# A change to a kernel

A Trainium2 kernel in raw Bass. Each change is traced through the code before it is run; then its result is given, and at the end why.

## The inputs

From the reference program:

~~~python
kernel_name = 'mk_hybrid_d1_jaxref_r8_4eb415'
~~~

The reference program's inputs, by name, type and shape:

~~~text
L0_attn_a_x: float32 [8, 256, 128]
L0_attn_a_gamma: float32 [128]
L0_attn_a_Wq: float32 [128, 1024]
L0_attn_a_Wkv: float32 [128, 128]
L0_attn_a_q_scale: float32 [64]
L0_attn_a_k_scale: float32 [64]
L0_attn_a_null_kv: float32 [2, 2, 64]
L0_attn_a_Wout: float32 [1024, 128]
L0_attn_b_Wq: float32 [128, 128]
L0_attn_b_bq: float32 [128]
L0_attn_b_Wk: float32 [128, 128]
L0_attn_b_bk: float32 [128]
L0_attn_b_Wv: float32 [128, 128]
L0_attn_b_bv: float32 [128]
L0_ffn_gate_w: float32 [8, 128]
L0_ffn_expert_bias: float32 [8]
L0_ffn_w_up: float32 [8, 176, 128]
L0_ffn_w_down: float32 [8, 128, 176]
L0_ffn_shared_w_up: float32 [176, 128]
L0_ffn_shared_w_down: float32 [128, 176]
~~~

## The kernel

This version passes the check below. Parts that the changes do not touch are left out, as marked.

~~~python
from contextlib import ExitStack
import concourse.bass as bass
from concourse import mybir
P = 128
SEQS, SEQ, DIM = 8, 256, 128
TILES = SEQ // P
HEADS, DH = 16, 64
PAIRS = HEADS // 2
NULLS = 2
PREFIX = 64
EXPERTS, HID = 8, 176
REST = HID - P
SIM_SCALE = 8.0
LN_EPS = 1e-5
# ... lines 15 to 18 left out
TAIL = SEQ - KEYS0 - P
# ... lines 20 to 44 left out
class Seq:
    def __init__(self, eng, value, parity):
        self.eng, self.value, self.parity, self.held = eng, value, parity, {}
    def step(self, d):
        return Seq(self.eng, self.value + d, (self.parity + d) % 2)
    def count(self, per, k):
        if isinstance(self.value, int):
            return max(0, per * self.value + k)
        if (per, k) not in self.held:
            self.held[per, k] = self.eng.snap(self.value * per + k)
        return self.held[per, k]
def hybrid_layer(nc, x_in, small_in, split_in, half_in, wq_in, wout_in, sdn_in, bsel_in, out, phases="AFBG"):
    ctx = ExitStack()
    with ctx:
        def sb(name, shape, dt=F32):
            return ctx.enter_context(nc.sbuf_tensor(name, shape, dt))
# ... lines 61 to 77 left out
        s_bn = sem("bn")
# ... lines 79 to 82 left out
        s_down = sem("down")
# ... lines 84 to 88 left out
        s_hq = sem("hq")
# ... lines 90 to 97 left out
        s_ln_rstd = sem("ln_rstd")
        s_ln_stats = sem("ln_stats")
        s_ln_ve = sem("ln_ve")
# ... lines 101 to 115 left out
        s_neghalf = sem("neghalf")
        s_normed = sem("normed")
# ... lines 118 to 140 left out
        s_s0 = sem("s0")
# ... lines 142 to 144 left out
        s_sq_shared = sem("sq_shared")
# ... lines 146 to 150 left out
        s_up = sem("up")
        s_wq_parts = sem("wq_parts")
        s_x_done = sem("x_done")
        s_xs = sem("xs")
        s_xsT = sem("xsT")
        s_xsT_psum = sem("xsT_psum")
        s_yT = sem("yT")
        s_yT_psum = sem("yT_psum")
        s_y_psum = sem("y_psum")
        s_zeros = sem("zeros")
        def alone(eng, seq):
            if not isinstance(seq.value, int):
                eng.nop(nofuse=True)
# ... lines 164 to 174 left out
        sdn = sb("sdn", [P, 2, DIM])
        bsel_w = sb("bsel_w", [P, PAIRS, P])
        bsel = sb("bsel", [P, PAIRS, P], F32R)
        neghalf = sb("neghalf", [P, 4])
# ... lines 179 to 192 left out
        def hf(name):
            return field(half, HALF_AT, name)
        ident = sm("ident")
        dsel = sm("dsel").rearrange("p (c m) -> p c m", c=PAIRS)
# ... lines 197 to 205 stand in the diff
        nT_lo = sb("nT_lo", [P, NULLS + 2 * GAP], F32R)
        kv = sb("kv", [P, 2, BLOCKS, 2 * DH])
        ksq = sb("ksq", [P, BLOCKS, DH])
# ... lines 209 to 230 left out
        yT_sb = sb("yT_sb", [P, SEQ])
# ... lines 232 to 237 left out
        top_at = sb("top_at", [P, TILES, 8], U32)
        chosen = sb("chosen", [P, 2, TILES, EXPERTS])
        gate_w = sb("gate_w", [P, 2, TILES, EXPERTS])
# ... lines 241 to 249 stand in the diff
        smax = sb("smax", [P, TILES])
        nmax = sb("nmax", [P, TILES])
        prob = qf[:, 0:3, :].rearrange("p a b -> p (a b)").rearrange("p (a b) -> p a b", a=2)
# ... lines 253 to 257 left out
        S1, O, DEN, M0, M1, FIN = banks[2:8]
        block = ctx.enter_context(nc.Block())
        @block.sync
        def _(sp):
# ... lines 262 to 275 left out
            sp.dma_start(sdn[:], sdn_in).then_inc(s_load_sdn, 16)
            done_before = {"A": 0, "F": SEQS, "B": 2 * SEQS, "G": 3 * SEQS}[phases[-1]]
            for b in range(SEQS):
                sp.wait_ge(s_x_done, done_before + b + 1)
                sp.dma_start(ov[b], x_all[:, TILES * b:TILES * (b + 1), :]).then_inc(s_stored, 16)
            sp.wait_ge(s_stored, 16 * SEQS)
        def x_of(seq):
            return x_all[:, bass.ds(seq.value * TILES, TILES), :]
# ... lines 284 to 302 stand in the diff
            nc.gpsimd.memset(nT_lo[:].bitcast(F32), 0.0).then_inc(s_zeros, 1)
            nc.gpsimd.memset(rn2[:].bitcast(F32), 0.0).then_inc(s_zeros, 1)
            nc.gpsimd.memset(rd2[:].bitcast(F32), 0.0).then_inc(s_zeros, 1)
            nc.gpsimd.memset(neghalf[:], -0.5).then_inc(s_neghalf, 1)
            pool.wait_ge(s_neghalf, 1)
            def k_norm(seq):
                pool.wait_ge(s_kss, seq.count(1, 1))
                nc.gpsimd.tensor_tensor(krn[:], kss[:], neghalf[:, 0:BLOCKS], ALU.pow).then_inc(s_krn, 1)
            def attend(seq, nxt, norm):
                for c in range(PAIRS):
# ... lines 313 to 330 left out
                    if norm and c == 3:
                        pool_rstd(pool, seq.step(2), 2, 1, LN_EPS)
                    if norm and c == 5:
                        pool_rstd(pool, seq.step(2), 2, 2, LN_EPS)
            first = Seq(pool, 0, 0)
            pool_rstd(pool, first, 2, 1, LN_EPS)
            pool_rstd(pool, first, 2, 2, LN_EPS)
            pool_rstd(pool, first.step(1), 2, 1, LN_EPS)
            k_norm(first)
            pool_rstd(pool, first.step(1), 2, 2, LN_EPS)
            attend(first, True, True)
            with pool.Fori(0, 2) as i:
# ... lines 343 to 347 left out
            def experts_phase(n):
                def norm(seq):
                    pool_rstd(pool, seq, 1, (2 + 2 * n) * SEQS + 1, LN_EPS)
                def scale_inputs(seq):
                    pool.wait_ge(s_gate_w, seq.count(1, n * SEQS + 1))
                    pool.wait_ge(s_xsT_psum, seq.count(2, 2 * n * SEQS))
                    for t in range(TILES):
                        x_bc = normed[:, seq.parity, t, :].unsqueeze(1).to_broadcast([P, EXPERTS, DIM])
                        w_bc = gate_w[:, seq.parity, t, :].unsqueeze(2).to_broadcast([P, EXPERTS, DIM])
# ... lines 357 to 378 stand in the diff
                causal_phase()
            if "G" in phases:
                experts_phase(1)
        @block.vector
        def _(dve):
# ... lines 384 to 402 stand in the diff
            dve.wait_ge(s_load_x[0], 16)
            s0 = Seq(dve, 0, 0)
            def x_in_a(seq):
                return lambda t: x_tile(seq, t)
            def half_norm(seq, which):
                return lambda t: normed[:, seq.parity, which * TILES + t, :]
            def norm1(seq):
                norm_stats(x_in_a(seq), seq, 2, 1)
            def norm2(seq):
                dve.wait_ge(s_nT_psum, seq.count(1, -1))
                norm_apply(x_in_a(seq), half_norm(seq, 0), seq, 2, 1)
                dve.wait_ge(s_normed, seq.count(2, 1))
                norm_stats(half_norm(seq, 0), seq, 2, 2)
            def norm3(seq):
                norm_apply(half_norm(seq, 0), half_norm(seq, 1), seq, 2, 2)
# ... lines 418 to 422 left out
            ts(wq[:], wq[:], sm("gamma"), None, ALU.mult).then_inc(dve_prep, 1)
            tt(qk_scale[:], sm("qs"), sm("ks"), ALU.mult).then_inc(dve_prep, 1)
            tt(bound[:], sm("qs_row"), sm("ks_row"), ALU.mult).then_inc(dve_prep, 1)
            dve.wait_ge(dve_prep, 3)
            nc.vector.tensor_copy(wq_hi[:], wq[:]).then_inc(dve_prep, 1)
            ts(qk_scale[:], qk_scale[:], SIM_SCALE, None, ALU.mult).then_inc(s_qk_scale, 1)
# ... lines 429 to 432 left out
            tt(wq_lo[:], wq[:], wq_hi[:].bitcast(F32), ALU.subtract).then_inc(s_wq_parts, 1)
            tt(split_lo[:], split_w[:], split_hi[:].bitcast(F32), ALU.subtract).then_inc(s_split_parts, 1)
            ts(bound_max[:], bound_max[:], -SIM_SCALE, EXP_ROOM, ALU.mult, ALU.add).then_inc(dve_prep, 1)
            dve.wait_ge(dve_prep, 7)
            ts(shift[:], bound_max[:], 0.0, None, ALU.min).then_inc(s_shift, 1)
# ... lines 438 to 443 left out
            def nT_low(seq):
# ... lines 445 to 448 left out
                tt(lo, M0[:].rearrange("p (k w) -> p k w", k=2), hi, ALU.subtract).then_inc(s_nT_lo, 1)
            def kv_take(seq):
# ... lines 451 to 453 left out
                nc.vector.tensor_copy(kv[:, par, 1:, :], M1[:, P:3 * P].rearrange("p (a b) -> p a b", a=2))
                tt(kv[:, par, 0, :], M1[:, 0:P], sm("nullpad"), ALU.add).then_inc(s_kv_chain, 1)
                dve.wait_ge(s_kv_chain, seq.count(3, 1))
                k = kv[:, par, :, 0:DH]
                tt(ksq[:], k, k, ALU.mult).then_inc(s_kv_chain, 1)
                dve.wait_ge(s_kv_chain, seq.count(3, 2))
                nc.vector.tensor_reduce(kss[:], ksq[:], AX.X, ALU.add).then_inc(s_kv_chain, 1)
                dve.wait_ge(s_kv_chain, seq.count(3, 3))
                ts(kss[:], kss[:], 1e-24, None, ALU.max).then_inc(s_kss, 1)
            def k_scale(seq):
# ... lines 464 to 467 left out
                tt(kn[:].rearrange("p a (b c) -> p a b c", b=2), k, r, ALU.mult).then_inc(s_kn, 1)
            def k_low(seq):
                dve.wait_ge(s_k_hi, seq.count(1, 1))
                par = seq.parity
                tt(k_lo[:, par], M1[:, 0:3 * P].rearrange("p (a b) -> p a b", a=3), k_hi[:, par].bitcast(F32),
                        ALU.subtract).then_inc(s_k_lo, 1)
            def q_sums(seq):
                dve.wait_ge(s_qss_psum, seq.count(1, 1))
                nc.vector.tensor_copy(qss_sb[:], M1[:, 0:SEQ]).then_inc(s_qss, 1)
            def q_rsqrt(seq):
                s, y, t1 = nw[:, 0], nw[:, 1], nw[:, 2]
                dve.wait_ge(s_qssT_psum, seq.count(1, 1))
                for t in range(TILES):
                    got = M0[:, t * P:(t + 1) * P].rearrange("p (g r) -> p g r", g=4)[:, :, 0:4]
                    got = got.rearrange("p g (u h) -> p h u g", u=2)
                    last = ts(s[:, t].rearrange("p (h u g) -> p h u g", h=2, u=2), got, 1e-24, None, ALU.max)
                last.then_inc(s_rsqrt_chain, 1)
                dve.wait_ge(s_rsqrt_chain, seq.count(13, 1))
                ts(t1.bitcast(I32), s.bitcast(I32), 1, None, ALU.logical_shift_right).then_inc(s_rsqrt_chain, 1)
                dve.wait_ge(s_rsqrt_chain, seq.count(13, 2))
                ts(y.bitcast(I32), t1.bitcast(I32), -1.0, float(0x5F3759DF), ALU.mult, ALU.add).then_inc(s_rsqrt_chain, 1)
                dve.wait_ge(s_rsqrt_chain, seq.count(13, 3))
                for step in range(3):
                    nc.vector.scalar_tensor_tensor(t1, y, -0.5, y, op0=ALU.mult, op1=ALU.mult).then_inc(s_rsqrt_chain, 1)
                    dve.wait_ge(s_rsqrt_chain, seq.count(13, 4 + 3 * step))
                    tt(t1, t1, s, ALU.mult).then_inc(s_rsqrt_chain, 1)
                    dve.wait_ge(s_rsqrt_chain, seq.count(13, 5 + 3 * step))
                    nc.vector.scalar_tensor_tensor(y, t1, 1.5, y, op0=ALU.add, op1=ALU.mult).then_inc(s_rsqrt_chain, 1)
# ... lines 496 to 498 left out
                tt(rn2[:, :, DH:DH + HEADS], y, rn2[:, :, 0:HEADS].bitcast(F32), ALU.subtract).then_inc(s_rn2, 1)
            def q_norm(seq, k):
                src = (M0, M1)[k % 2]
                dve.wait_ge(s_q_bc, seq.count(4, k + 1))
                q = qf[:, 2 * k:2 * k + 2, :]
                tt(q, q, src[:].rearrange("p (a b) -> p a b", a=2), ALU.mult).then_inc(s_qn, 1)
            def q_low(seq, k):
                dve.wait_ge(s_q_hi, seq.count(4, k + 1))
                par, c = seq.parity, slice(2 * k, 2 * k + 2)
                for h in range(2):
                    own, other = slice(DH * h, DH * h + DH), slice(DH - DH * h, 2 * DH - DH * h)
                    last = tt(q2[other, par, c, h, :], qf[own, c, :], q2[own, par, c, h, :].bitcast(F32), ALU.subtract)
                last.then_inc(s_q_lo, 1)
            def den_take(seq):
                dve.wait_ge(s_attended, seq.count(PAIRS, PAIRS))
                nc.vector.tensor_copy(den_sb[:], DEN[:, 0:SEQ])
                dve.wait_ge(s_o_sb, seq.count(4, 4))
                o = o_sb[:, seq.parity, :, SEQ - TAIL:SEQ]
                tail = DEN[:, SEQ:SEQ + PAIRS * TAIL].rearrange("p (a b) -> p a b", a=PAIRS)
                tt(o, o, tail, ALU.add).then_inc(s_den_sb, 1)
            def den_invert(seq):
                dve.wait_ge(s_denT_psum, seq.count(1, 1))
                nc.vector.tensor_copy(
                    den4[:], FIN[:, 0:SEQ].rearrange("p (t g r) -> p t g r", t=TILES, g=4)[:, :, :, 0:PAIRS]).then_inc(s_den_chain, 1)
                dve.wait_ge(s_den_chain, seq.count(4, 1))
                d = den4[:].rearrange("p t g r -> p t (g r)")
                tt(dent[:], d[:, :, 0:HEADS], d[:, :, HEADS:2 * HEADS], ALU.add).then_inc(s_den_chain, 1)
# ... lines 526 to 530 left out
                tt(rd2[:, :, DH:DH + HEADS], rd[:], rd2[:, :, 0:HEADS].bitcast(F32), ALU.subtract).then_inc(s_rd2, 1)
            def o_norm(seq, k):
                dve.wait_ge(s_o_bc, seq.count(4, k + 1))
                o = o_sb[:, seq.parity, 2 * k:2 * k + 2, :]
                tt(o, o, FIN[:].rearrange("p (a b) -> p a b", a=2), ALU.mult).then_inc(s_on, 1)
            def add_y(seq):
                dve.wait_ge(s_y_psum, seq.count(1, 1))
                tt(x_of(seq), x_of(seq), FIN[:, SEQ:2 * SEQ].rearrange("p (t d) -> p t d", t=TILES), ALU.add).then_inc(s_x_done, 1)
# ... lines 539 to 543 left out
            def attend(seq, prev, nxt, norm):
                n, p, far = seq.step(1), seq.step(-1), seq.step(2)
                for c in range(PAIRS):
                    if c == 0 and prev:
# ... lines 548 to 552 left out
                    if c == 1 and prev:
# ... lines 554 to 558 left out
                    if c == 3 and norm:
                        norm1(far)
                    if c == 3 and prev:
# ... lines 562 to 564 left out
                    if c == 4 and prev:
# ... lines 566 to 568 left out
                    if c == 5 and norm:
                        norm2(far)
                    if c == 5 and prev:
                        o_norm(p, 2)
                    if c == 6 and prev:
                        o_norm(p, 3)
                    if c == 6 and norm:
                        norm3(far)
# ... lines 577 to 580 left out
                if prev:
# ... lines 582 to 594 left out
            with dve.Fori(0, 2) as i:
# ... lines 596 to 605 left out
            add_y(last)
            def experts_phase(n):
                off = n * SEQS
# ... lines 609 to 620 stand in the diff
                    tt(tT_lo[:, seq.parity], M0[:, 0:SEQ], tT_hi[:, seq.parity].bitcast(F32), ALU.subtract).then_inc(s_tT_lo, 1)
                def choose(seq):
                    s = shifted(seq, off)
                    dve.wait_ge(s_tanh, s.count(1, 1))
                    ts(score[:], th[:], 0.5, 0.5, ALU.mult, ALU.add).then_inc(s_gate_chain, 1)
                    dve.wait_ge(s_gate_chain, s.count(6, 1))
                    tt(biased[:], score[:], sm("ebias").rearrange("p (t e) -> p t e", t=TILES), ALU.add).then_inc(s_gate_chain, 1)
# ... lines 628 to 639 left out
                    for j in range(2):
                        last = tt(chosen[:, j], top_at[:, :, j:j + 1].to_broadcast([P, TILES, EXPERTS]), io, ALU.is_equal)
                    last.then_inc(s_gate_chain, 1)
                    dve.wait_ge(s_gate_chain, s.count(6, 5))
                    tt(chosen[:, 0], chosen[:, 0], chosen[:, 1], ALU.add).then_inc(s_gate_chain, 1)
                    dve.wait_ge(s_gate_chain, s.count(6, 6))
                    tt(gate_w[:, seq.parity], score[:], chosen[:, 0], ALU.mult).then_inc(s_gate_w, 1)
                def squares(seq, us):
                    s = shifted(seq, off)
# ... lines 649 to 670 stand in the diff
                    nc.vector.tensor_copy(half[:], half_w[:]).then_inc(s_half_ready, 1)
                low(s0)
                choose(s0)
                x_norm(s0.step(1))
# ... lines 675 to 680 stand in the diff
                def x_norm(seq):
                    l = shifted(seq, 2 * SEQS)
                    src = lambda t: x_tile(seq, t)
                    norm_stats(src, l, 1, 1 + SEQS)
                    norm_apply(src, lambda t: normed[:, seq.parity, t, :], l, 1, 1 + SEQS)
                def low(seq):
                    s = shifted(seq, SEQS)
                    dve.wait_ge(s_tT_hi, s.count(1, 1))
                    tt(tT_lo[:, seq.parity], M0[:, 0:SEQ], tT_hi[:, seq.parity].bitcast(F32), ALU.subtract).then_inc(s_tT_lo, 1)
                def kv_bias(seq):
                    par = seq.parity
                    dve.wait_ge(s_b_qk, seq.count(1, 1))
                    ts(kT[:, par], M1[:, 0:SEQ], sm("bk"), None, ALU.add).then_inc(s_b_kT, 1)
                    dve.wait_ge(s_b_v, seq.count(1, 1))
                    bv = sm("bv").unsqueeze(1).to_broadcast([P, TILES, DIM])
                    tt(vb[:, par], S1[:, 0:SEQ].rearrange("p (t d) -> p t d", t=TILES), bv, ALU.add).then_inc(s_b_vb, 1)
                def maxima(seq):
# ... lines 698 to 702 left out
                    ts(nmax[:], smax[:], -CAUSAL_SCALE, None, ALU.mult).then_inc(s_b_nmax, 1)
                def add(seq):
                    dve.wait_ge(s_b_exp, seq.count(1, 1))
                    dve.wait_ge(s_x_done, seq.count(1, 2 * SEQS))
                    nc.vector.reciprocal(rsum[:], psums[:, seq.parity]).then_inc(s_rsum_chain, 1)
                    dve.wait_ge(s_rsum_chain, seq.count(1, 1))
                    dve.wait_ge(s_b_z, seq.count(1, 1))
                    for t in range(TILES):
# ... lines 711 to 721 stand in the diff
                s0 = Seq(dve, 0, 0)
                x_norm(s0)
                low(s0)
                x_norm(s0.step(1))
# ... lines 726 to 728 left out
                over_sequences(dve, body)
            if "F" in phases:
                dve.wait_ge(s_x_done, SEQS)
                experts_phase(0)
            if "B" in phases:
                dve.wait_ge(s_x_done, 2 * SEQS)
                causal_phase()
            if "G" in phases:
                dve.wait_ge(s_x_done, 3 * SEQS)
                experts_phase(1)
        @block.scalar
        def _(act):
            activate = nc.scalar.activation
            def nT_high(seq):
# ... lines 743 to 745 left out
                nc.scalar.copy(hi, M0[:].rearrange("p (k w) -> p k w", k=2)).then_inc(s_nT_hi, 1)
            def q_take(seq, k):
                src = (M0, M1, M0, M0)[k]
                act.wait_ge(s_q_psum, seq.count(4, k + 1))
                pair = slice(2 * k, 2 * k + 2)
                q = src[:].rearrange("p (a b) -> p a b", a=2)
# ... lines 752 to 756 left out
            def k_high(seq):
                act.wait_ge(s_kT_psum, seq.count(1, 1))
                act.wait_ge(s_attended, seq.count(PAIRS, -PAIRS))
                nc.scalar.copy(k_hi[:, seq.parity], M1[:, 0:3 * P].rearrange("p (a b) -> p a b", a=3)).then_inc(s_k_hi, 1)
            def rn_take(seq):
                act.wait_ge(s_rn2T_psum, seq.count(1, 1))
                act.wait_ge(s_q_bc, seq.count(4, 0))
                nc.scalar.copy(rn2T[:], M1[:, 0:SEQ]).then_inc(s_rn2T, 1)
            def q_high(seq, k):
                act.wait_ge(s_qn, seq.count(4, k + 1))
                par, c = seq.parity, slice(2 * k, 2 * k + 2)
                for h in range(2):
                    own = slice(DH * h, DH * h + DH)
                    last = nc.scalar.copy(q2[own, par, c, h, :], qf[own, c, :])
                last.then_inc(s_q_hi, 1)
            def rd_take(seq):
                act.wait_ge(s_rd2T_psum, seq.count(1, 1))
                nc.scalar.copy(rd2T[:], FIN[:, SEQ:2 * SEQ]).then_inc(s_rd2T, 1)
            def y_take(seq):
                act.wait_ge(s_yT_psum, seq.count(1, 1))
                nc.scalar.copy(yT_sb[:], FIN[:, 0:SEQ]).then_inc(s_yT, 1)
            def o_take(seq, k):
                act.wait_ge(s_attended, seq.count(PAIRS, 2 * k + 2))
                nc.scalar.copy(o_sb[:, seq.parity, 2 * k:2 * k + 2, :], O[:].rearrange("p (a b) -> p a b", a=2)).then_inc(s_o_sb, 1)
            def attend(seq, prev, nxt):
                n, p = seq.step(1), seq.step(-1)
                for c in range(PAIRS):
# ... lines 784 to 811 left out
                    if prev and c == 2:
                        rd_take(p)
                    if prev and c == 7:
                        y_take(p)
# ... lines 816 to 832 left out
            with act.Fori(0, 2) as i:
# ... lines 834 to 840 left out
            y_take(last)
            def experts_phase(n):
                off = n * SEQS
                def shifted(seq, by):
                    return Seq(act, seq.value + by, seq.parity)
# ... lines 846 to 852 stand in the diff
                    act.wait_ge(s_logits, s.count(1, 1))
# ... lines 854 to 867 stand in the diff
                        act.wait_ge(s_up, s.count(7, u + 1))
                        src = (S0[0], S0[1], S1, O)[u % 4][:].rearrange("p (a b) -> p a b", a=2)
                        if u:
                            act.wait_ge(s_hq, s.count(6, u - 6))
                            activate(hr[:, 2 * u - 2:2 * u, :], src, ACT.Relu).then_inc(s_relu, 1)
# ... lines 873 to 893 stand in the diff
                    act.wait_ge(s_tT_psum, s.count(1, 1))
                    act.wait_ge(s_b_v, seq.count(1, -1))
                    nc.scalar.copy(tT_hi[:, seq.parity], M0[:, 0:SEQ]).then_inc(s_tT_hi, 1)
# ... lines 897 to 905 left out
                                        accum_out=psums[:, par, t:t + 1])
                    last.then_inc(s_b_exp, 1)
                def probT_take(seq):
# ... lines 909 to 921 stand in the diff
                high(s0.step(1))
                q_bias(s0)
                exps(s0)
                over_sequences(act, body)
# ... lines 926 to 932 left out
        def _(pe):
            def mm(out_, lhsT, rhs, start=True, stop=True):
                return nc.tensor.matmul(out_, lhsT, rhs, start=start, stop=stop, skip_group_check=True)
            def mm3(out_, l_hi, l_lo, r_hi, r_lo, start=True, stop=True):
                mm(out_, l_lo, r_hi, start, False)
                mm(out_, l_hi, r_lo, False, False)
                return mm(out_, l_hi, r_hi, False, stop)
            def transpose_norms(seq):
                pe.wait_ge(s_normed, seq.count(2, 2))
                pe.wait_ge(s_qn, seq.count(4, -1))
                for t in range(2 * TILES):
                    last = nc.tensor.transpose(M0[:, t * P:(t + 1) * P], normed[:, seq.parity, t, :], ident)
                last.then_inc(s_nT_psum, 1)
            def project_kv(seq):
                pe.wait_ge(s_nT_lo, seq.count(1, 1))
                pe.wait_ge(s_qn, seq.count(4, 0))
                for b in range(BLOCKS):
                    cols = slice(b * P, (b + 1) * P)
                    last = mm3(M1[:, cols], nT_hi[:, cols], nT_lo[:, cols], hi_of("wkv"), lo_of("wkv"))
                last.then_inc(s_kv_psum, 1)
            def project_q(seq, k):
                dst = (M0, M1, M0, M0)[k]
# ... lines 955 to 960 left out
                rows = slice(NULLS + GAP, NULLS + GAP + SEQ)
                for j in range(2):
                    c = slice((2 * k + j) * P, (2 * k + j + 1) * P)
                    last = mm3(dst[:, j * SEQ:(j + 1) * SEQ], wq_hi[:, c], wq_lo[:, c], nT_hi[:, rows], nT_lo[:, rows])
                last.then_inc(s_q_psum, 1)
            def transpose_k(seq):
                pe.wait_ge(s_kn, seq.count(1, 1))
                pe.wait_ge(s_q_taken, seq.count(4, 2))
                for b in range(BLOCKS):
                    last = nc.tensor.transpose(M1[:, b * P:(b + 1) * P], kn[:, b, :], ident)
                last.then_inc(s_kT_psum, 1)
            def q_squares(seq):
                pe.wait_ge(s_q_taken, seq.count(4, 4))
                pe.wait_ge(s_k_lo, seq.count(1, 1))
                for c in range(PAIRS):
                    g = c % 4
                    last = mm(M1[32 * g:32 * g + 32, 0:SEQ], ssel[:, c // 4, :], qsq[:, c, :], c < 4, c >= 4)
# ... lines 978 to 983 left out
            def transpose_rn(seq):
                pe.wait_ge(s_rn2, seq.count(1, 1))
                for t in range(TILES):
                    last = nc.tensor.transpose(M1[:, t * P:(t + 1) * P], rn2[:, t, :].bitcast(F32), ident)
                last.then_inc(s_rn2T_psum, 1)
            def spread_rn(seq, k):
# ... lines 990 to 992 left out
                for j in range(2):
                    last = mm((M0, M1)[k % 2][:, j * SEQ:(j + 1) * SEQ], bsel[:, 2 * k + j, :], rn2T[:])
                last.then_inc(s_q_bc, 1)
            def sims0(seq, c):
                par = seq.parity
                pe.wait_ge(s_q_lo, seq.count(4, c // 2 + 1))
                for h in range(2):
                    dst = S0[c % 2][:, h * SEQ:(h + 1) * SEQ]
                    mm(dst, k_lo[:, par, 0, :], q2[:, par, c, h, :], True, False)
                    last = mm(dst, k_hi[:, par, 0, :], q2[:, par, c, h, :], False, True)
                last.then_inc(s_s0, 1)
            def sims1(seq, c):
# ... lines 1005 to 1007 left out
                for h in range(2):
                    dst = S1[:, h * Q1:(h + 1) * Q1]
                    mm(dst, k_lo[:, par, 1, :], q2[:, par, c, h, SEQ - Q1:], True, False)
                    last = mm(dst, k_hi[:, par, 1, :], q2[:, par, c, h, SEQ - Q1:], False, True)
                if c == 0:
                    pe.wait_ge(s_q_lo, seq.count(4, 4))
                    ends = q2[:, par].rearrange("p c h q -> p (c h) q")[:, :, SEQ - TAIL:]
                    dst = S1[:, 320:320 + HEADS * TAIL]
                    mm(dst, k_lo[:, par, 2, :], ends, True, False)
                    last = mm(dst, k_hi[:, par, 2, :], ends, False, True)
# ... lines 1018 to 1063 left out
            def project_out(seq):
                pe.wait_ge(s_on, seq.count(4, 4))
                for c in range(PAIRS):
                    last = mm(FIN[:, 0:SEQ], wout[:, c, :], o_sb[:, seq.parity, c, :], c == 0, c == PAIRS - 1)
                last.then_inc(s_yT_psum, 1)
            def transpose_y(seq):
                pe.wait_ge(s_yT, seq.count(1, 1))
                for t in range(TILES):
                    last = nc.tensor.transpose(FIN[:, SEQ + t * P:SEQ + (t + 1) * P], yT_sb[:, t * P:(t + 1) * P], ident)
                last.then_inc(s_y_psum, 1)
            def attend(seq, prev, nxt):
# ... lines 1075 to 1077 left out
                for c in range(PAIRS):
# ... lines 1079 to 1101 left out
                    if prev:
# ... lines 1103 to 1116 left out
                if prev:
# ... lines 1118 to 1136 left out
            with pe.Fori(0, 2) as i:
# ... lines 1138 to 1149 left out
            def transpose_norm(seq, signals_before, ln_before):
                s = Seq(pe, seq.value + signals_before, seq.parity)
                pe.wait_ge(s_normed, Seq(pe, seq.value + ln_before, 0).count(1, 1))
                for t in range(TILES):
                    last = nc.tensor.transpose(M0[:, t * P:(t + 1) * P], normed[:, seq.parity, t, :], ident)
                last.then_inc(s_tT_psum, 1)
            def experts_phase(n):
                off = n * SEQS
                def shifted(seq, by):
                    return Seq(pe, seq.value + by, seq.parity)
                def norms(seq):
                    pe.wait_ge(s_tanh, shifted(seq, off).count(1, 0))
                    transpose_norm(seq, n * 2 * SEQS, (2 + 2 * n) * SEQS)
                def gate(seq):
                    s = shifted(seq, n * 2 * SEQS)
                    pe.wait_ge(s_tT_lo, s.count(1, 1))
                    for t in range(TILES):
                        cols = slice(t * P, (t + 1) * P)
                        last = mm3(M0[:, SEQ + t * EXPERTS:SEQ + (t + 1) * EXPERTS], tT_hi[:, seq.parity, cols],
                                   tT_lo[:, seq.parity, cols], hi_of("gate"), lo_of("gate"))
# ... lines 1170 to 1183 stand in the diff
                sup_hi = hi_of("sup").rearrange("p (k m) -> p k m", k=2)
                sup_lo = lo_of("sup").rearrange("p (k m) -> p k m", k=2)
                def up(seq, us):
                    s = shifted(seq, off)
                    par = seq.parity
                    for u in us:
                        dst = (S0[0], S0[1], S1, O)[u % 4]
                        pe.wait_ge(s_relu, s.count(7, u - 3 if u >= 4 else u - 2 if u < 3 else -3))
                        if u == 0:
                            pe.wait_ge(s_xsT, s.count(2, 2))
                        for j in range(2):
                            cols = slice(j * SEQ, (j + 1) * SEQ)
                            if 1 <= u <= 4:
                                e = 2 * u - 2 + j
                                last = mm(dst[:, cols], wup[:, e, :], xsT[:, par, e, :])
                            elif u:
                                for h in range(2):
                                    e = 4 * (u - 5) + 2 * j + h
                                    last = mm(dst[DH * h:DH * h + DH, cols], wup_rest[:, e, :], xsT[:, par, e, :])
                            else:
                                last = mm3(dst[:, cols], sup_hi[:, j, :], sup_lo[:, j, :], tT_hi[:, par], tT_lo[:, par])
                        last.then_inc(s_up, 1)
                def down(seq):
                    s = shifted(seq, off)
# ... lines 1208 to 1229 stand in the diff
                norms(s0.step(1))
                gate(s0.step(1))
                if n == 0:
                    pe.wait_ge(s_half_ready, 1)
# ... lines 1234 to 1239 stand in the diff
                    transpose_norm(seq, SEQS, 3 * SEQS)
                def project(seq):
                    par = seq.parity
# ... lines 1243 to 1245 left out
                    for dst, w in ((S0[0], "wqb"), (M1, "wkb")):
                        last = mm3(dst[:, 0:SEQ], hi_of(w), lo_of(w), tT_hi[:, par], tT_lo[:, par])
                    last.then_inc(s_b_qk, 1)
                    pe.wait_ge(s_b_vb, seq.count(1, 0))
                    for t in range(TILES):
                        cols = slice(t * P, (t + 1) * P)
                        last = mm3(S1[:, cols], tT_hi[:, par, cols], tT_lo[:, par, cols], hi_of("wvb"), lo_of("wvb"))
                    last.then_inc(s_b_v, 1)
                def scores(seq):
# ... lines 1255 to 1258 left out
                    mm(O[:, 0:P], hf("identb"), hf("maskb"), True, False)
                    mm(O[:, 0:P], qT[:, par, 0:P], kT[:, par, 0:P], False, True)
                    mm(O[:, P:3 * P], qT[:, par, P:], kT[:, par, :], True, False)
                    mm(O[:, 2 * P:3 * P], hf("identb"), hf("maskb"), False, True).then_inc(s_b_s, 1)
                def attend_causal(seq):
# ... lines 1264 to 1266 left out
                    for k in range(3):
                        last = nc.tensor.transpose(DEN[:, k * P:(k + 1) * P], prob[:, par, k * P:(k + 1) * P], ident)
                    last.then_inc(s_b_pT, 1)
                def weigh(seq):
                    par = seq.parity
                    pe.wait_ge(s_b_probT, seq.count(1, 1))
                    pe.wait_ge(s_b_vb, seq.count(1, 1))
                    pe.wait_ge(s_x_done, seq.count(1, 2 * SEQS))
# ... lines 1275 to 1287 stand in the diff
                norms(s0)
                norms(s0.step(1))
                project(s0)
                scores(s0)
                over_sequences(pe, body)
# ... lines 1293 to 1298 left out
def pack(inputs):
# ... lines 1300 to 1350 left out
    half = {
        "wup": upT[:, :, :P].reshape(P, -1), "wup_rest": up_rest.reshape(P, -1),
        "wdn": dnT[:P].reshape(P, -1), "wdn_rest": dn_rest.reshape(P, -1),
        "identb": np.eye(P, dtype=np.float32),
# ... lines 1355 to 1358 left out
    return {
# ... lines 1360 to 1363 left out
        "sdn": np.ascontiguousarray(rows_to(arr("L0_ffn_shared_w_down").T, 2 * P).reshape(2, P, DIM).transpose(1, 0, 2)),
# ... lines 1365 to 1377 left out
~~~

## The check

Each version is built for the chip and then run in the instruction-level simulator with its race detector on. The run must end, and the outputs must be finite and agree with the reference within bounds. A version can fail by a data race, a semaphore race, a deadlock, NaN or inf, wrong values, a read of memory that it has not written, or a refusal by the build. The simulator fills memory that was never written with NaN and refuses most reads of bytes that still belong to an earlier tile.

## Change 1, to the kernel above

~~~diff
--- before.py
+++ after.py
@@ -197,9 +197,9 @@
         dsel2 = sm("dsel2").rearrange("p (c m) -> p c m", c=PAIRS)
         ssel = sm("ssel").rearrange("p (u m) -> p u m", u=2)
         stats = sb("stats", [P, TILES, 6])
-        mv = sb("mv", [P, TILES, 2])
-        ve = sb("ve", [P, TILES])
-        rstd = sb("rstd", [P, TILES])
+        mv = sb("mv", [P, 2, TILES, 2])
+        ve = sb("ve", [P, 2, TILES])
+        rstd = sb("rstd", [P, 2, TILES])
         normed = sb("normed", [P, 2, 2 * TILES, DIM])
         GAP = SEQ + P - NULLS
         nT_hi = sb("nT_hi", [P, NULLS + 2 * GAP], F32R)
@@ -241,9 +241,9 @@
         xs = sb("xs", [P, TILES, EXPERTS, DIM], BF16)
         xsT = sb("xsT", [P, 2, EXPERTS, SEQ], BF16)
         hr = sb("hr", [P, 12, SEQ], BF16)
-        hq = sb("hq", [P, 12, SEQ], BF16)
+        hq = sb("hq", [P, 2, 12, SEQ], BF16)
         sr = sb("sr", [P, 2, SEQ])
-        sq2 = sb("sq2", [P, 2, SEQ])
+        sq2 = sb("sq2", [P, 2, 2, SEQ])
         qT = qsq[:, 0:2, :]
         kT = qsq[:, 2:4, :]
         vb = qsq[:, 4:6, :].rearrange("p a (t d) -> p a t d", t=TILES)
@@ -284,19 +284,19 @@
         def x_tile(seq, t):
             return x_all[:, bass.ds(seq.value * TILES + t, 1), :].rearrange("p a d -> p (a d)")
         def over_sequences(eng, body):
-            body(Seq(eng, 0, 0), True, True)
+            body(Seq(eng, 0, 0), False, 3)
             with eng.Fori(0, 2) as i:
                 for h in range(1, 3):
-                    body(Seq(eng, i * 2 + h, h % 2), True, True)
-            body(Seq(eng, SEQS - 3, 1), True, True)
-            body(Seq(eng, SEQS - 2, 0), False, True)
-            body(Seq(eng, SEQS - 1, 1), False, False)
+                    body(Seq(eng, i * 2 + h, h % 2), True, 3)
+            body(Seq(eng, SEQS - 3, 1), True, 2)
+            body(Seq(eng, SEQS - 2, 0), True, 1)
+            body(Seq(eng, SEQS - 1, 1), True, 0)
         def pool_rstd(pool, seq, per, k, eps):
             pool.wait_ge(s_ln_stats, seq.count(per, k))
             alone(pool, seq)
-            nc.gpsimd.tensor_scalar(ve[:], mv[:, :, 1], eps, 1.0, ALU.add, ALU.mult).then_inc(s_ln_ve, 1)
+            nc.gpsimd.tensor_scalar(ve[:, seq.parity], mv[:, seq.parity, :, 1], eps, 1.0, ALU.add, ALU.mult).then_inc(s_ln_ve, 1)
             pool.wait_ge(s_ln_ve, seq.count(per, k))
-            nc.gpsimd.tensor_tensor(rstd[:], ve[:], neghalf[:, 0:TILES], ALU.pow).then_inc(s_ln_rstd, 1)
+            nc.gpsimd.tensor_tensor(rstd[:, seq.parity], ve[:, seq.parity], neghalf[:, 0:TILES], ALU.pow).then_inc(s_ln_rstd, 1)
         @block.gpsimd
         def _(pool):
             nc.gpsimd.memset(nT_hi[:].bitcast(F32), 0.0).then_inc(s_zeros, 1)
@@ -357,22 +357,24 @@
                         nc.gpsimd.tensor_tensor(xs[:, t], x_bc, w_bc, ALU.mult).then_inc(s_xs, 1)
                 def shared_square(seq):
                     pool.wait_ge(s_relu, seq.count(7, 7 * n * SEQS + 1))
-                    pool.wait_ge(s_down, seq.count(1, n * SEQS))
-                    nc.gpsimd.tensor_tensor(sq2[:], sr[:], sr[:], ALU.mult).then_inc(s_sq_shared, 1)
-                def body(s, far, near):
-                    if far:
-                        norm(s.step(2))
+                    pool.wait_ge(s_down, seq.count(1, n * SEQS - 1))
+                    nc.gpsimd.tensor_tensor(sq2[:, seq.parity], sr[:], sr[:], ALU.mult).then_inc(s_sq_shared, 1)
+                def body(s, prev, ahead):
                     shared_square(s)
-                    if near:
-                        scale_inputs(s.step(1))
+                    if ahead >= 3:
+                        norm(s.step(3))
+                    if ahead >= 2:
+                        scale_inputs(s.step(2))
                 first = Seq(pool, 0, 0)
-                norm(first)
-                norm(first.step(1))
-                scale_inputs(first)
+                for d in range(3):
+                    norm(first.step(d))
+                for d in range(2):
+                    scale_inputs(first.step(d))
                 over_sequences(pool, body)
             def causal_phase():
-                with pool.Fori(0, SEQS) as i:
-                    pool_rstd(pool, Seq(pool, i, 0), 1, 3 * SEQS + 1, LN_EPS)
+                with pool.Fori(0, SEQS // 2) as i:
+                    for h in range(2):
+                        pool_rstd(pool, Seq(pool, i * 2 + h, h), 1, 3 * SEQS + 1, LN_EPS)
             if "F" in phases:
                 experts_phase(0)
             if "B" in phases:
@@ -384,19 +386,19 @@
             tt = nc.vector.tensor_tensor
             ts = nc.vector.tensor_scalar
             def norm_stats(src, seq, per, k):
-                dve.wait_ge(s_ln_rstd, seq.count(per, k - 1))
+                dve.wait_ge(s_ln_stats, seq.count(per, k - 1))
                 for t in range(TILES):
                     last = nc.vector.bn_stats(stats[:, t, :], src(t))
                 last.then_inc(s_bn, 1)
                 dve.wait_ge(s_bn, seq.count(per, k))
                 alone(dve, seq)
                 for t in range(TILES):
-                    last = nc.vector.bn_aggr(mv[:, t, :], stats[:, t, :])
+                    last = nc.vector.bn_aggr(mv[:, seq.parity, t, :], stats[:, t, :])
                 last.then_inc(s_ln_stats, 1)
             def norm_apply(src, dst, seq, per, k):
                 dve.wait_ge(s_ln_rstd, seq.count(per, k))
                 for t in range(TILES):
-                    last = ts(dst(t), src(t), mv[:, t, 0:1], rstd[:, t:t + 1], ALU.subtract, ALU.mult)
+                    last = ts(dst(t), src(t), mv[:, seq.parity, t, 0:1], rstd[:, seq.parity, t:t + 1], ALU.subtract, ALU.mult)
                 last.then_inc(s_normed, 1)
                 return last
             dve.wait_ge(s_load_small, 16)
@@ -609,12 +611,11 @@
                 lnb = (1 if n == 0 else 3) * SEQS
                 def shifted(seq, by):
                     return Seq(dve, seq.value + by, seq.parity)
+                def x_stats(seq):
+                    norm_stats(lambda t: x_tile(seq, t), shifted(seq, lnb), 1, 1 + SEQS)
                 def x_norm(seq):
                     dve.wait_ge(s_xs, shifted(seq, off).count(2, -2))
-                    l = shifted(seq, lnb)
-                    src = lambda t: x_tile(seq, t)
-                    norm_stats(src, l, 1, 1 + SEQS)
-                    norm_apply(src, lambda t: normed[:, seq.parity, t, :], l, 1, 1 + SEQS)
+                    norm_apply(lambda t: x_tile(seq, t), lambda t: normed[:, seq.parity, t, :], shifted(seq, lnb), 1, 1 + SEQS)
                 def low(seq):
                     s = shifted(seq, n * 2 * SEQS)
                     dve.wait_ge(s_tT_hi, s.count(1, 1))
@@ -649,22 +650,28 @@
                     for u in us:
                         dve.wait_ge(s_relu, s.count(7, u + 1))
                         if u == 1:
-                            dve.wait_ge(s_down, s.count(1, 0))
+                            dve.wait_ge(s_down, s.count(1, -1))
                         h = hr[:, 2 * u - 2:2 * u, :]
-                        tt(hq[:, 2 * u - 2:2 * u, :], h, h, ALU.mult).then_inc(s_hq, 1)
+                        tt(hq[:, seq.parity, 2 * u - 2:2 * u, :], h, h, ALU.mult).then_inc(s_hq, 1)
                 def add(seq):
-                    s = shifted(seq, off)
-                    dve.wait_ge(s_down, s.count(1, 1))
-                    tt(x_of(seq), x_of(seq), FIN[:, 0:SEQ].rearrange("p (t d) -> p t d", t=TILES), ALU.add).then_inc(s_x_done, 1)
-                def body(s, far, near):
-                    if far:
+                    s = shifted(seq, SEQS + off)
+                    dve.wait_ge(s_y_psum, s.count(1, 1))
+                    tt(x_of(seq), x_of(seq), FIN[:, SEQ:2 * SEQ].rearrange("p (t d) -> p t d", t=TILES), ALU.add).then_inc(s_x_done, 1)
+                def body(s, prev, ahead):
+                    if ahead >= 2:
                         x_norm(s.step(2))
-                    squares(s, range(1, 7))
-                    if far:
+                    if ahead >= 3:
+                        x_stats(s.step(3))
+                    if ahead >= 2:
                         low(s.step(2))
                         choose(s.step(2))
-                    add(s)
+                    squares(s, range(1, 5))
+                    if prev:
+                        add(s.step(-1))
+                    squares(s, range(5, 7))
                 s0 = Seq(dve, 0, 0)
+                for d in range(3):
+                    x_stats(s0.step(d))
                 x_norm(s0)
                 if n == 0:
                     dve.wait_ge(s_load_half, 16)
@@ -675,6 +682,7 @@
                 low(s0.step(1))
                 choose(s0.step(1))
                 over_sequences(dve, body)
+                add(s0.step(SEQS - 1))
             def causal_phase():
                 def shifted(seq, by):
                     return Seq(dve, seq.value + by, seq.parity)
@@ -711,11 +719,11 @@
                         last = nc.vector.scalar_tensor_tensor(x_tile(seq, t), FIN[:, t * P:(t + 1) * P], rsum[:, t:t + 1],
                                                               x_tile(seq, t), op0=ALU.mult, op1=ALU.add)
                     last.then_inc(s_x_done, 1)
-                def body(s, far, near):
-                    if far:
+                def body(s, prev, ahead):
+                    if ahead >= 2:
                         x_norm(s.step(2))
                         low(s.step(2))
-                    if near:
+                    if ahead >= 1:
                         kv_bias(s.step(1))
                         maxima(s.step(1))
                     add(s)
@@ -846,7 +854,7 @@
                 def high(seq):
                     s = shifted(seq, n * 2 * SEQS)
                     act.wait_ge(s_tT_psum, s.count(1, 1))
-                    act.wait_ge(s_up, shifted(seq, off).count(7, -7))
+                    act.wait_ge(s_up, shifted(seq, off).count(7, -13))
                     nc.scalar.copy(tT_hi[:, seq.parity], M0[:, 0:SEQ]).then_inc(s_tT_hi, 1)
                 def tanh(seq):
                     s = shifted(seq, off)
@@ -854,14 +862,13 @@
                     act.wait_ge(s_gate_w, s.count(1, 0))
                     activate(th[:], M0[:, SEQ:SEQ + TILES * EXPERTS].rearrange("p (t e) -> p t e", t=TILES), ACT.Tanh,
                                   scale=0.5).then_inc(s_tanh, 1)
-                def xsT_take(seq):
+                def xsT_take(seq, k):
                     s = shifted(seq, off)
-                    for k, src in ((0, M1), (1, DEN)):
-                        act.wait_ge(s_xsT_psum, s.count(2, k + 1))
-                        if k == 0:
-                            act.wait_ge(s_up, s.count(7, -7))
-                        nc.scalar.copy(xsT[:, seq.parity, 4 * k:4 * k + 4, :],
-                                            src[:].bitcast(BF16).rearrange("p (e q) -> p e q", e=4)).then_inc(s_xsT, 1)
+                    act.wait_ge(s_xsT_psum, s.count(2, k + 1))
+                    if k == 0:
+                        act.wait_ge(s_up, s.count(7, -7))
+                    nc.scalar.copy(xsT[:, seq.parity, 4 * k:4 * k + 4, :],
+                                   (M1, DEN)[k][:].bitcast(BF16).rearrange("p (e q) -> p e q", e=4)).then_inc(s_xsT, 1)
                 def relus(seq, us):
                     s = shifted(seq, off)
                     for u in us:
@@ -873,21 +880,32 @@
                         else:
                             act.wait_ge(s_sq_shared, s.count(1, 0))
                             activate(sr[:], src, ACT.Relu).then_inc(s_relu, 1)
-                def body(s, far, near):
-                    relus(s, range(7))
-                    if far:
+                def y_take(seq):
+                    act.wait_ge(s_down, shifted(seq, off).count(1, 1))
+                    nc.scalar.copy(yT_sb[:], FIN[:, 0:SEQ]).then_inc(s_yT, 1)
+                def body(s, prev, ahead):
+                    relus(s, [0])
+                    if ahead >= 2:
                         high(s.step(2))
-                    if near:
-                        xsT_take(s.step(1))
-                    if far:
+                    if ahead >= 1:
+                        xsT_take(s.step(1), 0)
+                    if ahead >= 2:
                         tanh(s.step(2))
+                    if ahead >= 1:
+                        xsT_take(s.step(1), 1)
+                    relus(s, range(1, 4))
+                    if prev:
+                        y_take(s.step(-1))
+                    relus(s, range(4, 7))
                 s0 = Seq(act, 0, 0)
                 high(s0)
                 tanh(s0)
                 high(s0.step(1))
                 tanh(s0.step(1))
-                xsT_take(s0)
+                xsT_take(s0, 0)
+                xsT_take(s0, 1)
                 over_sequences(act, body)
+                y_take(s0.step(SEQS - 1))
             def causal_phase():
                 def high(seq):
                     s = Seq(act, seq.value + SEQS, seq.parity)
@@ -909,13 +927,13 @@
                     act.wait_ge(s_b_pT, seq.count(1, 1))
                     act.wait_ge(s_b_z, seq.count(1, 0))
                     nc.scalar.copy(probT[:], DEN[:, 0:3 * P]).then_inc(s_b_probT, 1)
-                def body(s, far, near):
-                    if far:
+                def body(s, prev, ahead):
+                    if ahead >= 2:
                         high(s.step(2))
-                    if near:
+                    if ahead >= 1:
                         q_bias(s.step(1))
                     probT_take(s)
-                    if near:
+                    if ahead >= 1:
                         exps(s.step(1))
                 s0 = Seq(act, 0, 0)
                 high(s0)
@@ -1170,14 +1188,15 @@
                     last.then_inc(s_logits, 1)
                 def transpose_xs(seq):
                     s = shifted(seq, off)
-                    pe.wait_ge(s_xs, s.count(2, 2))
                     pe.wait_ge(s_xsT, s.count(2, 0))
-                    for k, dst in ((0, M1), (1, DEN)):
-                        d = dst[:].bitcast(BF16).rearrange("p (e q) -> p e q", e=4)
-                        for e in range(4):
-                            for t in range(TILES):
+                    for t in range(TILES):
+                        pe.wait_ge(s_xs, s.count(2, t + 1))
+                        for k, dst in ((0, M1), (1, DEN)):
+                            d = dst[:].bitcast(BF16).rearrange("p (e q) -> p e q", e=4)
+                            for e in range(4):
                                 last = nc.tensor.transpose(d[:, e, t * P:(t + 1) * P], xs[:, t, 4 * k + e, :], hf("identb"))
-                        last.then_inc(s_xsT_psum, 1)
+                            if t == TILES - 1:
+                                last.then_inc(s_xsT_psum, 1)
                 wup = hf("wup").rearrange("p (e m) -> p e m", e=EXPERTS)
                 wup_rest = hf("wup_rest").rearrange("p (e m) -> p e m", e=EXPERTS)
                 wdn = half[:, HALF_AT["wdn"][0]:HALF_AT["wdn_rest"][1]].rearrange("p (u m) -> p u m", u=12)
@@ -1208,22 +1227,28 @@
                     pe.wait_ge(s_hq, s.count(6, 6))
                     pe.wait_ge(s_x_done, s.count(1, (1 + n) * SEQS))
                     pe.wait_ge(s_sq_shared, s.count(1, 1))
-                    for t in range(TILES):
-                        dst, cols = FIN[:, t * P:(t + 1) * P], slice(t * P, (t + 1) * P)
-                        for u in range(12):
-                            mm(dst, hq[:, u, cols], wdn[:, u, :], u == 0, False)
-                        for j in range(2):
-                            last = mm(dst, sq2[:, j, cols], sdn[:, j, :], False, j == 1)
+                    for u in range(12):
+                        mm(FIN[:, 0:SEQ], wdn[:, u, :], hq[:, seq.parity, u, :], u == 0, False)
+                    for j in range(2):
+                        last = mm(FIN[:, 0:SEQ], sdn[:, j, :], sq2[:, seq.parity, j, :], False, j == 1)
                     last.then_inc(s_down, 1)
-                def body(s, far, near):
-                    up(s, range(7))
-                    if far:
+                def y_rows(seq):
+                    transpose_y(shifted(seq, SEQS + off))
+                def body(s, prev, ahead):
+                    up(s, [0])
+                    if ahead >= 2:
                         norms(s.step(2))
-                    if near:
+                    if ahead >= 1:
                         transpose_xs(s.step(1))
-                    if far:
+                    if ahead >= 2:
                         gate(s.step(2))
-                    down(s)
+                    up(s, range(1, 4))
+                    if prev:
+                        down(s.step(-1))
+                    up(s, range(4, 6))
+                    if prev:
+                        y_rows(s.step(-1))
+                    up(s, [6])
                 s0 = Seq(pe, 0, 0)
                 norms(s0)
                 gate(s0)
@@ -1234,6 +1259,8 @@
                     pe.wait_ge(s_load_sdn, 16)
                 transpose_xs(s0)
                 over_sequences(pe, body)
+                down(s0.step(SEQS - 1))
+                y_rows(s0.step(SEQS - 1))
             def causal_phase():
                 def norms(seq):
                     pe.wait_ge(s_tT_lo, Seq(pe, seq.value + SEQS, 0).count(1, 0))
@@ -1275,13 +1302,13 @@
                     mm(FIN[:, 0:P], probT[:, 0:P], vb[:, par, 0, :])
                     mm(FIN[:, P:2 * P], probT[:, P:2 * P], vb[:, par, 0, :], True, False)
                     mm(FIN[:, P:2 * P], probT[:, 2 * P:], vb[:, par, 1, :], False, True).then_inc(s_b_z, 1)
-                def body(s, far, near):
-                    if far:
+                def body(s, prev, ahead):
+                    if ahead >= 2:
                         norms(s.step(2))
-                    if near:
+                    if ahead >= 1:
                         project(s.step(1))
                     attend_causal(s)
-                    if near:
+                    if ahead >= 1:
                         scores(s.step(1))
                     weigh(s)
                 s0 = Seq(pe, 0, 0)
~~~

### Trace

1. The hunks, in order.
- `mv`, `ve`, `rstd` gain a parity axis of 2.
- `hq` and `sq2` gain a parity axis.
- `over_sequences` passes `prev, ahead`; `pool_rstd` indexes by `seq.parity`.
- Pool experts: `s_down` wait relaxed to -1; `norm` runs three ahead, `scale_inputs` two ahead, with prologues of 3 and 2. The causal Pool loop is split by parity.
- DVE `norm_stats`: the wait moves from `s_ln_rstd` to `s_ln_stats`; `norm_apply` is indexed by parity.
- DVE experts: `x_stats` split from `x_norm`; `add` now reads `FIN[:, SEQ:2 * SEQ]` on `s_y_psum`; the prologue has three `x_stats`; a final `add` follows. The causal body is renamed.
- ACT: `high` waits -13; `xsT_take` is split by k; `y_take` is added, with body and epilogue.
- PE: `transpose_xs` goes t-outer; `down` is transposed; `y_rows`, body and epilogue are new; causal flags renamed.

2. Shapes. `mv[:, seq.parity, :, 1]` is [P, TILES], as are `ve[:, seq.parity]` and `neghalf[:, 0:TILES]`. `mv[:, seq.parity, t, 0:1]` and `rstd[:, seq.parity, t:t + 1]` are [P, 1] pointer scalars in fp32, one dtype, as the Trainium skill's VectorE page asks. Growth is 6 KiB for `hq` (12·256·2 bytes) and 2 KiB for `sq2`, plus a few bytes. The allocations are partly left out, so no total can be formed.

3. Does phase A survive the moved wait in `norm_stats`? For one sequence, `norm1` writes `mv[par]` (k=1). `norm2` runs `norm_apply`, which waits `s_ln_rstd >= count(2, 1)`, so Pool has read `mv[par]` and finished the power. It then waits `s_normed >= count(2, 1)` before stats k=2 overwrite `mv[par]`. `norm3` waits for rstd k=2 before the next sequence in the printed loop order. The wait on `s_ln_rstd` inside `norm_apply` does the work that the old line did. This closes for the printed steady state; the DVE prologue of A is left out.

4. The experts' steady state. `body(s)` runs `x_norm(s.step(2))` and then `x_stats(s.step(3))`. For s=0: apply 2 (slot 0), then stats 3 (slot 1). Slot 1 last held sequence 1. If `x_norm(1)` has been issued earlier, its wait on `s_ln_rstd` covers Pool's read of slot 1. For s=4: apply 6 in slot 0, stats 7 in slot 1, whose holder 5 was applied in body 3. For s=5, `ahead` is 2, and apply 7 happens with no stats. So the steady state never has more than two sequences between stats and apply, and two slots suffice there.

5. The experts' prologue on DVE, with real numbers:
`for d in range(3): x_stats(s0.step(d))`, and only then `x_norm(s0)`.
`s0.step(d)` gives parities 0, 1, 0, and `shifted` keeps the parity. `bn_aggr` therefore writes slot 0 for sequence 0, slot 1 for sequence 1, and slot 0 again for sequence 2. `mv` was declared `[P, 2, TILES, 2]`, so sequence 2 lands on the bytes of sequence 0.
Question: is Pool's read of sequence 0 ordered before the third write? Pool's first `norm` reads `mv[:, 0, :, 1]` after `s_ln_stats >= count(1, 2 * SEQS + 1)` with value 0 and n=0, that is 17. DVE's stats for sequence 2 use `shifted` value 2+8=10, per=1, k=9: the waits are `s_ln_stats >= 18` and `s_bn >= 19`. Both semaphores are raised by DVE itself (`last.then_inc(s_ln_stats, 1)`, `last.then_inc(s_bn, 1)`). The removed line waited `s_ln_rstd >= 18`, which would have needed Pool's work on the first two sequences. No `s_ln_rstd`, `s_ln_ve` or other Pool semaphore is waited on by DVE between its three stats.
The Pool read of `mv[:, 0]` for sequence 0 and the DVE `bn_aggr` write of `mv[:, 0]` for sequence 2 are unordered. The engines run in parallel and synchronise only through semaphores, as the Trainium skill's architecture page says.

6. Does something earlier on DVE order it anyway? On entry DVE waits `s_x_done >= SEQS`, which concerns phase A and precedes stats 0. `alone` on DVE does nothing here, because `seq.value` is an int. The suspicion stands.
A second effect: `x_norm(s0)` then takes its mean from `mv[:, 0, t, 0:1]`, which by DVE's program order holds sequence 2. Its `rstd[:, 0]` is also open: `s_ln_rstd >= 17` lets DVE read while Pool's `norm(first.step(2))` writes `rstd[:, 0]`, since that norm needs only `s_ln_stats >= 19`, already raised before `x_norm(s0)`. That is a second unordered pair, and the mean would be wrong on every schedule.

7. The down path. PE `down(s-1)` writes `FIN[:, 0:SEQ]` from bf16 `wdn[:, u, :]` ([P, 128]) and 256 columns of `hq`, then fp32 `sdn` with `sq2`; the output is 256 fp32, inside one bank. Its `s_x_done` wait, 8 + seq for n=0 and 24 + seq for n=1, puts the previous sequence's DVE read before it. ACT `y_take` waits `s_down`; `transpose_y` waits `s_yT`; `add` waits `s_y_psum`. Both counters carry 8 from phase A, matched by `shifted(seq, SEQS + off)` on PE and DVE. FIN's users are therefore chained PE, ACT, PE, DVE. The transposes clear bits, but the accumulation in the lower half is finished. This closes.

8. Slots of `hq` and `sq2`. `squares(s)` waits `s_down` at count -1, so `down(s-2)`, the last reader of that parity, is done. `shared_square` has the same form. This holds.

9. `high(s+2)` waits `s_up >= 7(s+2) - 13 = 7s + 1`: `up` 0 of s has finished reading `tT_hi[par]`. `up` waits for `xsT` on u=0, and PE runs its matmuls in program order. This closes.

10. Cycle check of body s. PE's `down(s-1)` needs the squares of s-1 (DVE's previous body), and ACT's `y_take` comes after relu 3, which needs `up` 3, issued before `down`. `up` 5 needs relu 2; `y_rows` needs `y_take`; `up` 6 follows. DVE's `add(s-1)` follows squares 1 to 4, which need `up` 4, issued ahead of `y_rows`. No cycle shows.

11. `transpose_xs` waits `s_xs` at `t + 1` per tile and signals each bank at the last t, so the first tile's transposes run early into M1 and DEN. These are guarded by `s_xsT` at `count(2, 0)`. The causal Pool loop gives counts 25 to 32, parity matching DVE's `seq.parity`. Both are in order.

12. Weighing. The prologue fault is met on every schedule on entering phase F: three statistics are taken before the first apply into two slots, and the wait that held DVE back for Pool is gone. The race detector is on, and the conflicting pair (Pool's read of `mv[:, 0]`, DVE's third `bn_aggr`) lies before any output of that phase. Wrong means would follow if the run went on, but the unordered access comes first. The forecast is a data race.

Verdict before the run: it fails with a data race (chance of passing: 3 in 100).

### Result

The version failed with a data race.

~~~text
RaceCondition: Single-core race (core 0)
WRITE(mv) without proper synchronization with prior op READ(mv) which is Pool instruction #251, but this WRITE is only synchronized with Pool instructions through #250.
Prior Instruction I-500 :  PL TensorScalarPtr wait:S[ln_stats]>=17 out=[dt.float32@ve_set:[[4, 128], [1, 2]]] in=[dt.float32@mv_set+1:[[8, 128], [2, 2]], 0.00001, 1] op0=AluOpType.add reverse0=False op1=AluOpType.mult reverse1=False apply_transpose=False is_tensor_scalar_addr=False is_scalar_tensor_tensor=False is_tensor_tensor_scan=False negate_second_output=False  update:S[ln_ve]++1
Current Instruction I-1660 : DVE BNStatsAggregate wait:S[bn]>=19 out=[dt.float32@mv_set:[[8, 128], [1, 2]]] in=[dt.float32@stats_set:[[12, 128], [1, 6]]] 
~~~

## Trying a fix

Step 5 found it: the message's READ is Pool's `s_ln_stats` >= 17 operation, its WRITE the DVE aggregate after `s_bn` >= 19. The third `x_stats` needs an `s_ln_rstd` wait first; moving it below `x_norm(s0)` supplies that and cures step 6's second pair too.

~~~diff
--- before.py
+++ after.py
@@ -671,7 +671,8 @@
                     squares(s, range(5, 7))
                 s0 = Seq(dve, 0, 0)
-                for d in range(3):
+                for d in range(2):
                     x_stats(s0.step(d))
                 x_norm(s0)
+                x_stats(s0.step(2))
                 if n == 0:
                     dve.wait_ge(s_load_half, 16)
~~~

`x_norm(s0)` waits `s_ln_rstd` >= 17 in phase F, after Pool's read of slot 0, and reads its mean and `rstd` before the third `x_stats` raises `s_ln_stats` to 19 for Pool's next write there. The counts stay the same. Pool's third `norm` now waits for that apply, which needs only Pool's first, so no cycle arises. The remaining risk is a later fault in the new down path or left-out lines; the recounted waits there close. Chance of passing: 88 in 100.

The patched version passed the check.

The pass confirms that applying sequence 0 before the third statistics removes both unordered pairs and that phases F, B and G then run to the end. The patched version was not run on a chip. It cures the fault and keeps the parity slots and the steady-state lookahead; it gives up only the third statistics' lead over the first apply.

## Why change 1 failed

The deciding rule is from the code and the Trainium skill's architecture page: engines are ordered only by semaphores. Before the change, each statistic was applied before the next was taken, and `norm_stats` waited on Pool's `s_ln_rstd`, which protected the single `mv`.

A chip would be harmed (not run): besides the race, `x_norm(s0)` takes its mean from bytes already rewritten for sequence 2.

The trace in hindsight. The forecast was right. Step 5 decided it: the parities 0, 1, 0 and the lost wait on `s_ln_rstd`.

Step 10 has a false count: "`up` 5 needs relu 2". `up` 5 waits `s_relu` at `7s + 2`, which relus 0 and 1 satisfy, so it needs relu 1. Its finding of no cycle is unaffected.

Step 6's second faults, the open read of `rstd[:, 0]` and the wrong mean, hold for the failing version and are absent from the patched version.

Step 3 rests in part on phase A's left-out DVE prologue. The patched version passed in the simulator alone, and no run tested one of the hunks of steps 7 to 11 by itself.

To carry over. When a buffer gains a parity axis and a cross-engine wait is dropped in exchange, count in the prologue, as in the steady state, how many producers run before the first consumer, and check that each reuse of a slot comes after every earlier read of it, across engines by a wait or a chain of waits.
